# A change to a kernel

A Trainium2 kernel in raw Bass. Each change is traced through the code before it is run; then its result is given, and at the end why.

## The inputs

The reference program's inputs, by name, type and shape:

~~~text
x: float32 [6250, 128]
src: int32 [106250]
dst: int32 [106250]
edge_attr_64: float32 [106250, 64]
edge_weight: float32 [106250]
L0_gnn_W1: float32 [128, 192]
L0_gnn_b1: float32 [128]
L0_gnn_W2: float32 [128, 128]
L0_gnn_b2: float32 [128]
L0_gnn_Wih: float32 [384, 128]
L0_gnn_bih: float32 [384]
L0_gnn_Whh: float32 [384, 128]
L0_gnn_bhh: float32 [384]
L1_gnn_W: float32 [128, 128]
L1_gnn_bias: float32 [128]
L2_gnn_W: float32 [128, 128]
L2_gnn_b: float32 [128]
L2_gnn_prelu_w: float32 [1]
L3_gnn_W1: float32 [128, 256]
L3_gnn_b1: float32 [256]
L3_gnn_W2: float32 [256, 256]
L3_gnn_b2: float32 [256]
L3_gnn_W3: float32 [256, 128]
L3_gnn_b3: float32 [128]
~~~

## The kernel

This version passes the check below. Parts that the changes do not touch are left out, as marked.

~~~python
from contextlib import ExitStack
import concourse.bass as bass
from concourse import mybir
P = 128
N = 6250
E = 106250
FD = 128
ED = 64
HID = 256
NB = (N + P - 1) // P
NP = NB * P
TS = 16
STEPS = -(-E // (P * TS))
T = STEPS * TS
TR = -(-T // P) * P
TH = 4
W = 64
# ... lines 18 to 20 left out
CB = 7
CHUNKS = NB // CB
EPS = 1e-5
VT = 20
NK = (NB + 1) // 2
NV = 5
SUBS = -(-NK // 2)
HALF = 7
SORT_AT = 4
STAGES = 3
GB = 4
GROUPS = -(-NB // GB)
CHK = 7
CHKS = NB // CHK
LOWS = (16, 24)
LAP = 4 * GB * P
PER_GROUP = 17
EARLY_BY, LATE_BY = 1, 18
FAR = 1e6
assert CHUNKS * CB == NB and CHKS * CHK == NB and E <= T * P and HS * TH == T and HS % 2 == 0
# ... lines 41 to 46 stand in the diff
AX = mybir.AxisListType
def free_at_first(eng, *sems):
    for sem in sems:
        eng.sem_inc(sem, 1)
class Chain:
    def __init__(self, eng, sem):
        self.eng, self.sem, self.n = eng, sem, 0
# ... lines 54 to 57 left out
def wait_apart(eng, sem, value, passed):
    eng.wait_ge(sem, value)
    eng.sem_inc(passed, 1)
def taken_by(eng, sem, value):
    eng.wait_ge(sem, value)
    eng.sem_clear(sem)
# ... lines 64 to 71 left out
def reg_loop(eng, n, body):
    with eng.Fori(0, n) as i:
        body(i)
def build(nc, a, out):
    with ExitStack() as ctx:
        def sb(name, shape, dt=F32, c=ctx):
            return c.enter_context(nc.sbuf_tensor(name, shape, dt))
# ... lines 79 to 81 left out
        def sem(name):
            phase_sems.append(nc.alloc_semaphore(name=name))
            return phase_sems[-1]
# ... lines 85 to 89 left out
        p_table = nc.dram_tensor("p_table", [NP, FD], F32).ap()
        tables = [nc.dram_tensor(f"x_table{i}", [NP, 3 * FD], BF16).ap() for i in range(2)]
        tables += [nc.dram_tensor("x_table2", [NP, FD], F32).ap()]
# ... lines 93 to 99 stand in the diff
        iota_row = sb("iota_row", [P, P])
        iota_blk = sb("iota_blk", [P, NB])
        ident = sb("ident", [P, P])
# ... lines 103 to 154 left out
        with ExitStack() as c:
# ... lines 156 to 177 left out
            with nc.Block() as block:
                @block.sync
                def _(sp):
# ... lines 181 to 187 left out
                    for to, name in loads:
                        sp.dma_start(to[:], a[name]).then_inc(weights_in, 16)
# ... lines 190 to 243 left out
                def _(pe):
# ... lines 245 to 250 left out
                    mm.then_inc(rep_done, 1)
# ... lines 252 to 257 left out
        with ExitStack() as c:
# ... lines 259 to 263 left out
            with nc.Block() as block:
                @block.sync
                def _(sp):
# ... lines 267 to 273 left out
                    sp.wait_ge(left_zero, 16 * (2 * NP // (2 * P)))
                @block.tensor
                def _(pe):
                    pe.wait_ge(xt_in, 16)
                    for q, (j, n) in enumerate(PG):
# ... lines 279 to 283 left out
                        mm.then_inc(p_mul, 1)
# ... lines 285 to 291 left out
        with ExitStack() as c:
# ... lines 293 to 314 left out
            slots = sb("slots", [P, 2, NV + 1, NK + 1], BF16, c)
            source = sb("source", [P, 2, NK + 1], F32, c)
            hot_s = sb("hot_s", [P, 2, 2 * HALF, 2 * P], BF16, c)
            arena = rows_a[:].bitcast(BF16)
            hot_d = arena[:, 0:4 * P * HALF].rearrange("p (h k c) -> p h k c", h=2, c=P)
            hot_w = arena[:, 4 * P * HALF:16 * P * HALF].rearrange("p (h v k c) -> p h v k c", h=2, v=3, c=P)
            ring = x_room[:, 0:RING * TH * FD].rearrange("p (q e) -> p q e", q=RING)
# ... lines 322 to 328 stand in the diff
            self_c = sb("self_c", [P, NB], F32, c)
            self_w = sb("self_w", [P, NB], F32, c)
            deg_left = sb("deg_left", [P, NB, 3], F32, c)
# ... lines 332 to 334 left out
            ps_deg = ps("ps_deg", [P, 512], c)
            ps_mat = ps("ps_mat", [P, 3, 512], c)
# ... lines 337 to 341 left out
            hots_ready, filled, evicted = sem("hots_ready"), sem("filled"), sem("evicted")
# ... lines 343 to 346 left out
            staged_out = [sem(f"staged_out{q}") for q in range(STAGES)]
            rec_ready, rec_out = sem("rec_ready"), sem("rec_out")
            count_ready, counted = sem("count_ready"), sem("counted")
# ... lines 350 to 358 stand in the diff
                return min(u, NARROW) * NK + max(u - NARROW, 0) * (NK + 6)
            def stores(n):
                return 1 if n // SUBS < NARROW else 3
            def place(u, s):
                if u < NARROW:
                    return None if s % 2 else u * (SUBS // 2 + 1) + s // 2
# ... lines 365 to 373 left out
            def sub_pairs(s):
                return [k for k in (2 * s, 2 * s + 1) if k < NK]
            def sub_cols(s):
                return min(4 * P, NP - s * 4 * P)
# ... lines 378 to 380 left out
            with nc.Block() as block:
                @block.vector
                def _(dve):
# ... lines 384 to 442 left out
                    def sort_out(u):
                        dve.wait_ge(sorted_, u + 1)
                        found = ps_sort[:, 0:NV * (NK + 1)].rearrange("p (v k) -> p v k", v=NV)
                        V.tensor_copy(slots[:, u % 2, 0:NV, :], found).then_inc(slots_ready, 1)
# ... lines 447 to 453 left out
                    def one_hots(u, h):
# ... lines 455 to 459 left out
                        for j, k in enumerate(range(ks.start, min(ks.stop, NK))):
                            if u and k % 2 == 0:
                                dve.wait_ge(filled, fill_of(u - 1, k // 2, 2) + 1)
# ... lines 463 to 465 left out
                        if u:
                            dve.wait_ge(filled, fills_of_batch(u - 1, h))
# ... lines 468 to 473 left out
                        for v in range(3):
                            V.tensor_tensor(hot_w[:, h, v, 0:n, :], hot_d[:, h, 0:n, :],
                                            per_row(slots[:, u % 2, 2 + v, ks], P), ALU.mult).then_inc(hots_ready, 1)
# ... lines 477 to 485 left out
                    def add_sums(i):
# ... lines 487 to 492 left out
                        V.tensor_tensor(to[1], to[1], pa[:, W:2 * W], ALU.add).then_inc(added, 1)
# ... lines 494 to 519 left out
                    dve.wait_ge(filled, fills_before(NB) + 1)
# ... lines 521 to 573 left out
                    dve.sem_inc(rec_ready, 1)
# ... lines 575 to 583 left out
                def _(pe):
                    def ranks(u):
# ... lines 586 to 590 left out
                        for t in range(VT - 1):
                            mm = nc.tensor.matmul(at[:, t + 1:VT, :], ones_b[:],
                                                  in_pair[:, t:t + 1, 0:NK].to_broadcast([P, VT - 1 - t, NK]),
                                                  start=False, stop=(t == VT - 2))
                        mm.then_inc(ranked, 1)
                    def sort(u):
                        pe.wait_ge(lots_ready, 2 * u + 2)
                        for t in range(VT):
                            mm = nc.tensor.matmul(ps_sort[:, 0:NV * (NK + 1)], at_rank[:, :, t],
                                                  spread[:, t].rearrange("p v k -> p (v k)"),
                                                  start=(t == 0), stop=(t == VT - 1))
                        mm.then_inc(sorted_, 1)
                    def blocks(n):
                        u, s = divmod(n, SUBS)
                        m, j0 = batch_of(n)
                        h = m % 2
                        pe.wait_ge(hots_ready, hots_before(u + 1) if h else
                                   hots_before(u) + 2 * HALF + (0 if u < NARROW else 3))
# ... lines 609 to 647 stand in the diff
                        pe.wait_ge(edge_in[i % 2], 16 * (i // 2 + 1))
                        if j >= 2:
                            pe.wait_ge(pre_done, j - 1)
                        for t in range(TH):
                            mm = nc.tensor.matmul(pm[:, j % 2, t * FD:(t + 1) * FD],
                                                  edge[:, i % 2, (h * TH + t) * P:(h * TH + t + 1) * P], w1eT[:],
                                                  start=True, stop=True)
                        mm.then_inc(edge_mul, 1)
                    def sum_part(i):
# ... lines 657 to 660 left out
                        for h in range(2):
                            j = 2 * i + h
                            for t in range(TH):
                                mm = nc.tensor.matmul(pa[:, h * W:(h + 1) * W], msg[:, j % 4, t * FD:(t + 1) * FD],
                                                      hot[:, j % 4, t, :], start=(t == 0), stop=(t == TH - 1))
                        mm.then_inc(step_sum, 1)
# ... lines 667 to 689 left out
                    nc.tensor.matmul(ps_deg[:, 0:DEG], zero[:, 0:P], zero[:, 0:DEG], start=False, stop=True).then_inc(filled, 1)
# ... lines 691 to 693 left out
                def _(act):
                    for n in range(UN):
                        (u, s), q = divmod(n, SUBS), n % STAGES
# ... lines 697 to 714 stand in the diff
                                act.wait_ge(pre_done, e + 1)
                                nc.scalar.activation(msg[:, e % 4], msg[:, e % 4], ACT.Relu).then_inc(msg_done, 1)
                @block.gpsimd
# ... lines 718 to 727 left out
                def _(sp):
# ... lines 729 to 733 left out
                    edges(0)
                    edges(1)
                    for n in range(UN):
# ... lines 737 to 745 stand in the diff
                            edges(e // 2 + 1)
                    for q in range(STAGES):
                        sp.wait_ge(staged_out[q], 16 * sum(stores(i) for i in range(q, UN, STAGES)))
                    sp.wait_ge(rec_ready, 1)
                    sp.dma_start(left_rec, rec).then_inc(rec_out, 16)
                    sp.wait_ge(rec_out, 16)
            clear_sems()
            with ExitStack() as c2:
                rec_t = sb("rec_t", [P, 8], F32, c2)
# ... lines 755 to 758 left out
                rest_in, rest_go, rest_rows, rest_edge = sem("rest_in"), sem("rest_go"), sem("rest_rows"), sem("rest_edge")
                rest_hot, rest_mul, rest_msg, rest_used = sem("rest_hot"), sem("rest_mul"), sem("rest_msg"), sem("rest_used")
# ... lines 761 to 763 left out
                def rest_loop(eng, a_tile, at_start, at_end):
                    rounds = eng.value_load(left_i[0:1, 1:2], min_val=1, max_val=NB)
                    tiles = eng.value_load(left_i[0:1, 3:4], min_val=1, max_val=T)
                    def a_round(v):
                        at_start(v)
                        reg_loop(eng, tiles, lambda t: a_tile(v, t))
                        at_end(v)
# ... lines 771 to 773 left out
                with nc.Block() as block:
                    @block.sync
                    def _(sp):
                        def a_tile(v, t):
                            taken_by(sp, rest_used, 1)
                            sp.dma_start(rec_t[:], left_rec[:, bass.ds(t, 1), :].rearrange("p t q -> p (t q)")
                                         ).then_inc(rest_in, 16)
                            sp.dma_start(edge1[:], a["edge_feat"][:, bass.ds(t * P, P)]).then_inc(rest_edge, 16)
                        rest_loop(sp, a_tile, nothing, nothing)
                    @block.gpsimd
                    def _(pool):
                        def a_tile(v, t):
                            taken_by(pool, rest_go, 1)
                            pool.sem_inc(passed2, 1)
                            pool.indirect_dma_start(row1[:], None, p_table,
                                                    bass.IndirectOffsetOnAxis(rec_t[:, 0:1].bitcast(U32), 0)
                                                    ).then_inc(rest_rows, 16)
                            taken_gathered(pool, rest_rows, 16)
                            pool.sem_inc(rest_got, 1)
                        rest_loop(pool, a_tile, nothing, nothing)
                    @block.tensor
                    def _(pe):
# ... lines 796 to 800 left out
                        def a_tile(v, t):
                            taken_by(pe, rest_edge, 16)
                            nc.tensor.matmul(pm[:, 0, 0:FD], edge1[:], w1eT[:], start=True, stop=True).then_inc(rest_mul, 1)
                            taken_by(pe, rest_hot, 3)
                            taken_by(pe, rest_msg, 1)
                            nc.tensor.matmul(ps_deg[:, 0:1], hot2[:, 0, :], ones[:, 0:1], start=False, stop=False)
                            nc.tensor.matmul(ps_deg[:, 1:2], hot2[:, 0, :], rec_t[:, 7:8], start=False, stop=False)
                            nc.tensor.matmul(ps_deg[:, 2:3], hot2[:, 2, :], ones[:, 0:1], start=False, stop=False)
                            nc.tensor.matmul(pa[:, 0:P], row1[:], hot2[:, 1, :], start=False, stop=False).then_inc(rest_used, 1)
# ... lines 810 to 819 left out
                    def _(dve):
# ... lines 821 to 823 left out
                        def a_tile(v, t):
                            taken_by(dve, rest_in, 16)
                            dve.sem_inc(rest_go, 1)
                            V.tensor_tensor(near[:], rec_t[:, 2:5], iota_blk[:, bass.ds(v, 1)].to_broadcast([P, 3]),
                                            ALU.subtract).then_inc(rest_near, 1)
                            taken_by(dve, rest_near, 1)
                            for q in range(3):
                                V.tensor_scalar(hot2[:, q, :], iota_row[:], near[:, q:q + 1], None,
                                                ALU.is_equal).then_inc(rest_hot, 1)
                            taken_by(dve, rest_got, 1)
                            taken_by(dve, rest_mul, 1)
                            V.tensor_tensor(row1[:], row1[:], pm[:, 0, 0:FD], ALU.add).then_inc(rest_near, 1)
                            taken_by(dve, rest_near, 1)
                            V.tensor_scalar(row1[:], row1[:], 0.0, None, ALU.max).then_inc(rest_msg, 1)
                        def at_end(v):
# ... lines 839 to 842 left out
                            V.tensor_tensor(to, to, pa[:, 0:P], ALU.add).then_inc(rest_near, 1)
                            taken_by(dve, rest_near, 2)
                            dve.sem_inc(rest_read, 1)
# ... lines 846 to 869 left out
        with ExitStack() as c:
# ... lines 871 to 883 left out
            with nc.Block() as block:
                @block.tensor
                def _(pe):
                    for n in range(NB):
# ... lines 888 to 890 left out
                        if b == 0:
                            pe.wait_ge(xt_in[ch % 2], 16 * (ch // 2 + 1))
# ... lines 893 to 904 left out
                def _(act):
                    for ch in range(CHUNKS):
# ... lines 907 to 912 left out
                        nc.scalar.activation(t1[:, :, 0:FD], y2[:, ch % 2], ACT.Square).then_inc(act_out, 1)
# ... lines 914 to 916 left out
                def _(sp):
# ... lines 918 to 920 left out
                    for ch in range(CHUNKS + 2):
                        if ch < CHUNKS:
                            if ch >= 2:
                                sp.wait_ge(conv_done, (ch - 1) * CB)
                            sp.dma_start(x_t[:, ch % 2], a["x_feat"][:, ch * CB * P:(ch + 1) * CB * P]
                                         ).then_inc(xt_in[ch % 2], 16)
                        if ch >= 2:
                            js = slice((ch - 2) * CB, (ch - 1) * CB)
                            sp.wait_ge(rows_ready, ch - 1)
                            sp.dma_start(tables[0].rearrange("(b p) c -> p b c", p=P)[:, js, :], triples[:, js, :]
                                         ).then_inc(rows_out[ch % 2], 16)
# ... lines 932 to 936 left out
                def _(dve):
# ... lines 938 to 943 left out
                    for ch in range(CHUNKS):
# ... lines 945 to 954 left out
                        dve.wait_ge(conv_read, (ch + 1) * CB)
# ... lines 956 to 960 left out
                        dve.sem_inc(act_in, 1)
# ... lines 962 to 985 left out
                        V.tensor_copy(planes[:, 2, js, :], rest).then_inc(rows_ready, 1)
                        dve.wait_ge(rows_ready, ch + 1)
# ... lines 988 to 992 left out
        def layer(name, kind, K, Fo, given, mats, self_n, dis_in, bias, dis_out, wts, table, table_out, made, stored, slots,
# ... lines 994 to 1026 left out
            fwd_before = [sum(has_fwd[:p]) * CHKS + (ch if has_fwd[p] else 0) for p in range(len(products)) for ch in range(CHKS)]
# ... lines 1028 to 1041 left out
            if lows == 1:
                for g, n in zip(tasks, starts):
                    if g * GB < low_n:
                        assert sum(len(js) for js in beside[:n]) < PER_GROUP * (g + LAP // (GB * P)) - EARLY_BY
            FINISH = 1 if kind in ("hidden", "hidden2") else 2
            RL = 3 if two else 4
            HL = 2 if two else 4
            pas = 1 if two else 3
# ... lines 1050 to 1056 stand in the diff
                left = sb(f"left_{name}", [P, lefts, K, GB * P], F32, c)
                diag = sb(f"diag_{name}", [P, 2, GB, P], F32, c)
                own = None if exact else sb(f"own_{name}", [P, 2, GB, P], F32, c)
                ys = 1 if kind in ("hidden", "hidden2") else 2
                y2 = sb(f"y_{name}", [P, ys, GB, Fo], F32, c)
                t1 = None if kind in ("hidden", "hidden2") else sb(f"t1_{name}", [P, GB, Fo], F32, c)
# ... lines 1063 to 1069 left out
                rec_t = sb(f"rec_{name}", [P, 8], F32, c)
# ... lines 1071 to 1073 left out
                rest_s = sums_room[:, 0:wide].rearrange("p (k c) -> p k c", c=P)
# ... lines 1075 to 1079 left out
                po = ps(f"po_{name}", [P, 2, K, 512], c)
                pcs = 1 if exact and kind != "last" else 2
                pc = ps(f"pc_{name}", [P, pcs, Fo * GB], c)
                pw = ps(f"pw_{name}", [P, 512], c) if two else None
                pl = ps(f"pl_{name}", [P, 512], c)
# ... lines 1085 to 1090 stand in the diff
                conv_done, conv_read = sem(f"conv_done_{name}"), sem(f"conv_read_{name}")
                y_ready, turned, turned_read, wide_done = (sem(f"y_ready_{name}"), sem(f"turned_{name}"),
                                                           sem(f"turned_read_{name}"), sem(f"wide_done_{name}"))
# ... lines 1094 to 1098 left out
                rest_in, rest_rows, rest_near, rest_hot = (sem(f"rest_in_{name}"), sem(f"rest_rows_{name}"),
                                                           sem(f"rest_near_{name}"), sem(f"rest_hot_{name}"))
                rest_used, rest_round, rest_read, rest_out = (sem(f"rest_used_{name}"), sem(f"rest_round_{name}"),
                                                              sem(f"rest_read_{name}"), sem(f"rest_out_{name}"))
                rest_go, rest_got, rest_keep, rest_free = (sem(f"rest_go_{name}"), sem(f"rest_got_{name}"),
# ... lines 1104 to 1108 left out
                EARLY = 2 if exact else CHKS + 1
                assert exact or sum(len(js) for js in beside[:EARLY - 1]) <= RL
                def blocks_in(g):
                    return min(GB, NB - g * GB)
# ... lines 1113 to 1116 left out
                def rest_counts(eng):
                    rounds = eng.value_load(left_i[0:1, 0:1], min_val=1, max_val=NB)
                    tiles = eng.value_load(left_i[0:1, 2:3], min_val=1, max_val=T)
                    return rounds, tiles
# ... lines 1121 to 1124 left out
                with nc.Block() as block:
                    @block.sync
                    def _(sp):
                        for p, g in enumerate(products):
                            nb = blocks_in(g)
                            for ch in range(CHKS):
                                n = p * CHKS + ch
                                if has_fwd[p]:
                                    m = fwd_before[n]
                                    q = m % slots
                                    if m >= slots:
                                        sp.wait_ge(chunk_used, fwd_chunks[m - slots] + 1)
                                    sp.dma_start(mat[:, q, 0:nb].rearrange("p d s c -> p d (s c)"),
                                                 mats[0][g * GB:g * GB + nb, :, ch * CHK * P:(ch + 1) * CHK * P].rearrange(
# ... lines 1139 to 1151 stand in the diff
                            rounds, tiles = rest_counts(pool)
                            def a_round(v):
                                def a_tile(t):
                                    taken_by(pool, rest_go, 1)
                                    pool.sem_inc(passed, 1)
                                    for q in range(kinds):
                                        at = kinds - 1 - q
                                        pool.indirect_dma_start(
                                            row2[:, q, :], None, table,
                                            bass.IndirectOffsetOnAxis(rec_t[:, at:at + 1].bitcast(U32), 0)
                                        ).then_inc(rest_rows, 16)
                                    taken_gathered(pool, rest_rows, 16 * kinds)
                                    pool.sem_inc(rest_got, 1)
                                reg_loop(pool, tiles, a_tile)
                            reg_loop(pool, rounds, a_round)
                        def rows_of_step(j):
                            if j >= RL:
                                wait_apart(pool, planes_ready if exact else step_sum, j - RL + 1, passed)
# ... lines 1170 to 1181 left out
                    def _(pe):
                        free_at_first(pe, rest_used)
                        def rest():
                            rounds, tiles = rest_counts(pe)
                            def a_round(v):
                                def a_tile(t):
                                    taken_by(pe, rest_got, 1)
                                    taken_by(pe, rest_hot, kinds)
                                    for q in range(kinds):
                                        for k in range(row_n // P):
                                            o = k if exact else 0
                                            mm = nc.tensor.matmul(pl[:, o * P:(o + 1) * P], row2[:, q, k * P:(k + 1) * P],
                                                                  hot2[:, q, :], start=False, stop=False)
                                    mm.then_inc(rest_used, 1)
                                taken_by(pe, rest_read, 1)
                                nc.tensor.matmul(pl[:, 0:wide], zero[:, 0:P], zero[:, 0:wide], start=True, stop=False)
                                reg_loop(pe, tiles, a_tile)
                                nc.tensor.matmul(pl[:, 0:wide], zero[:, 0:P], zero[:, 0:wide], start=False,
                                                 stop=True).then_inc(rest_round, 1)
                            reg_loop(pe, rounds, a_round)
                            taken_by(pe, rest_read, 1)
                        def half_step(j):
# ... lines 1204 to 1210 left out
                            for k in range(K):
                                for t in range(TH):
                                    for v in range(3):
                                        rows = split[:, j % 2, v, t, k * P:(k + 1) * P] if exact else ring[:, j % RL, t, v * P:(v + 1) * P]
                                        mm = nc.tensor.matmul(pa[:, j % pas, k * W:(k + 1) * W], rows, hot[:, j % HL, t, :],
                                                              start=(t == 0 and v == 0), stop=(t == TH - 1 and v == 2))
                            mm.then_inc(step_sum, 1)
                        def chunk(n):
                            p, ch = divmod(n, CHKS)
                            g = products[p]
                            steps = steps_at(n)
                            after = [((i + 1) * CHK) // (len(steps) + 1) for i in range(len(steps))]
# ... lines 1223 to 1229 stand in the diff
                                pe.wait_ge(mat_in[m % slots], 16 * (m // slots + 1))
                            if ch == 0 and p >= 2:
                                pe.wait_ge(taken, sum(at < n for at in starts))
                            for j in range(CHK):
                                s = ch * CHK + j
# ... lines 1235 to 1241 stand in the diff
                                            po[:, p % 2, k, 0:nb * P].rearrange("p (d c) -> p d c", c=P),
                                            rows[:, s, k * P:(k + 1) * P], cols,
                                            start=(s == 0 and q == 0), stop=False)
                                if j == CHK - 1:
                                    mm.then_inc(chunk_used, 1)
# ... lines 1247 to 1249 left out
                        def own_part(f, b, alone):
# ... lines 1251 to 1255 left out
                            for k in range(K):
                                for d in range(nb):
                                    rows = given[:, g * GB + d, k * P:(k + 1) * P] if exact else own[:, f % 2, d, :]
                                    mm = nc.tensor.matmul(po[:, b, k, d * P:(d + 1) * P], rows, diag[:, f % 2, d, :],
                                                          start=alone, stop=(alone or d == nb - 1))
                            mm.then_inc(summed, 1)
                        def conv(f):
# ... lines 1263 to 1275 left out
                            mm.then_inc(conv_done, 1)
                        def turn(f):
                            pe.wait_ge(y_ready, f + 1)
                            for k in range(2):
                                for d in range(blocks_in(tasks[f])):
                                    mm = nc.tensor.transpose(pc[:, 0, (k * GB + d) * P:(k * GB + d + 1) * P],
                                                             y2[:, f % ys, d, k * P:(k + 1) * P], ident[:])
                            mm.then_inc(turned, 1)
                        def widths(f):
# ... lines 1285 to 1287 left out
                            for d in range(blocks_in(tasks[f])):
                                for k in range(2):
                                    mm = nc.tensor.matmul(pw[:, d * P:(d + 1) * P], y_t[:, k, d * P:(d + 1) * P],
                                                          l3w3[:, k, :], start=(k == 0), stop=(k == 1))
                            mm.then_inc(wide_done, 1)
                        for n in range(ENDS):
                            p, ch = divmod(n, CHKS)
# ... lines 1295 to 1305 left out
                            for f, at in enumerate(starts):
                                if at == n + 1 and at % CHKS in LATER:
                                    own_part(f, (p - 1) % 2, True)
                            if p < len(products) and ch == CHKS - 1:
                                own_part(starts.index(n + 1 + FIRST), p % 2, False)
                    @block.scalar
                    def _(act):
                        rounds, tiles = rest_counts(act)
                        free_at_first(act, rest_free)
                        def a_round(v):
                            def a_tile(t):
                                taken_by(act, rest_used, 1)
                                act.dma_start(rec_t[:], left_rec[:, bass.ds(t, 1), :].rearrange("p t q -> p (t q)")
                                              ).then_inc(rest_in, 16)
                            reg_loop(act, tiles, a_tile)
                            taken_by(act, rest_keep, 1)
                            act.dma_start(left_sum[:, 0:K, bass.ds(v * P, P)], rest_s).then_inc(rest_out, 16)
                            taken_by(act, rest_out, 16)
                            act.sem_inc(rest_free, 1)
                        reg_loop(act, rounds, a_round)
                        def load_left(f):
                            g = tasks[f]
                            nb = blocks_in(g)
                            if f >= lefts:
                                act.wait_ge(taken, f - lefts + 1)
                            act.dma_start(left[:, f % lefts, :, 0:nb * P], left_sum[:, 0:K, g * GB * P:(g * GB + nb) * P]
                                          ).then_inc(left_in[f % 2], 16)
                        def high(j):
# ... lines 1334 to 1336 left out
                            for t in range(TH):
                                part = nc.scalar.activation(split[:, j % 2, 0, t, :], ring[:, j % RL, t, :], ACT.Copy,
                                                            scale=low_weight[:, j * TH + t:j * TH + t + 1])
                            part.then_inc(high_ready, 1)
                        def mid(j):
                            act.wait_ge(high_off, j + 1)
                            nc.scalar.copy(split[:, j % 2, 1], ring[:, j % RL]).then_inc(mid_ready, 1)
                        def store(f):
# ... lines 1345 to 1347 left out
                            if kind == "last":
                                if nb * P + g * GB * P <= N:
                                    act.dma_start(out[g * GB * P:(g * GB + nb) * P, :].rearrange("(b p) f -> p b f", p=P),
                                                  x[:, js, :]).then_inc(rows_out[f % 2], 16)
                                else:
                                    act.dma_start(out[g * GB * P:N, :], x[0:N - g * GB * P, g * GB, :]
                                                  ).then_inc(rows_out[f % 2], 16)
# ... lines 1355 to 1366 stand in the diff
                                if exact and j + 2 < low_js:
                                    high(j + 2)
                            for f, piece in at_task(n):
                                nb = blocks_in(tasks[f])
                                if piece == 0 and f + 1 < TASKS:
                                    load_left(f + 1)
# ... lines 1373 to 1390 left out
                    def _(dve):
                        chain = Chain(dve, d_dve)
                        V = nc.vector
                        def rest():
                            rounds, tiles = rest_counts(dve)
                            free_at_first(dve, rest_read)
                            def a_round(v):
                                def a_tile(t):
                                    taken_by(dve, rest_in, 16)
                                    dve.sem_inc(rest_go, 1)
                                    V.tensor_tensor(near[:, 0:kinds], rec_t[:, near_at:near_at + kinds],
                                                    iota_blk[:, bass.ds(v, 1)].to_broadcast([P, kinds]),
                                                    ALU.subtract).then_inc(rest_near, 1)
                                    taken_by(dve, rest_near, 1)
                                    for q in range(kinds):
                                        V.tensor_scalar(hot2[:, q, :], iota_row[:], near[:, q:q + 1],
                                                        rec_t[:, 7:8] if weighted else 1.0,
                                                        ALU.is_equal, ALU.mult).then_inc(rest_hot, 1)
                                reg_loop(dve, tiles, a_tile)
                                taken_by(dve, rest_round, 1)
                                taken_by(dve, rest_free, 1)
                                V.tensor_copy(rest_s, pl[:, 0:wide].rearrange("p (k c) -> p k c", c=P)).then_inc(rest_near, 1)
                                taken_by(dve, rest_near, 1)
                                dve.sem_inc(rest_read, 1)
                                dve.sem_inc(rest_keep, 1)
                            reg_loop(dve, rounds, a_round)
# ... lines 1417 to 1422 left out
                        def off_high(j):
                            dve.wait_ge(high_ready, j + 1)
                            for t in range(TH):
                                row = ring[:, j % RL, t, :]
                                part = V.scalar_tensor_tensor(out=row, in0=row, scalar=low_weight[:, j * TH + t:j * TH + t + 1],
                                                              in1=split[:, j % 2, 0, t, :], op0=ALU.mult, op1=ALU.subtract)
                            part.then_inc(high_off, 1)
# ... lines 1430 to 1433 left out
                        def add_sums(j):
# ... lines 1435 to 1438 left out
                            to = acc[:, :, bass.ds(at, W)]
                            V.tensor_tensor(to, to, pa[:, j % pas, 0:K * W].rearrange("p (k c) -> p k c", c=W),
                                            ALU.add).then_inc(added, 1)
                        def own_rows(f):
# ... lines 1443 to 1447 left out
                            if not exact:
                                mark = V.tensor_tensor(own[:, f % 2, 0:nb, :], x[:, js, :], per_row(dis_in[:, js], FD), ALU.mult)
                            mark.then_inc(self_ready, 1)
                        def add_rev(n):
# ... lines 1452 to 1460 stand in the diff
                            nb = blocks_in(g)
                            dve.wait_ge(summed, f + 1)
# ... lines 1463 to 1635 left out
~~~

## The check

Each version is built for the chip and then run in the instruction-level simulator with its race detector on. The run must end, and the outputs must be finite and agree with the reference within bounds. A version can fail by a data race, a semaphore race, a deadlock, NaN or inf, wrong values, a read of memory that it has not written, or a refusal by the build. The simulator fills memory that was never written with NaN and refuses most reads of bytes that still belong to an earlier tile.

## Change 1, to the kernel above

~~~diff
--- before.py
+++ after.py
@@ -41,6 +41,7 @@
 F32 = mybir.dt.float32
 BF16 = mybir.dt.bfloat16
 I32 = mybir.dt.int32
+U8 = mybir.dt.uint8
 U32 = mybir.dt.uint32
 ALU = mybir.AluOpType
 ACT = mybir.ActivationFunctionType
@@ -93,7 +94,7 @@
         h_table = nc.dram_tensor("h_table", [NP, HID], F32).ap()
         m_table = nc.dram_tensor("m_table", [NP, FD], F32).ap()
         counts_fwd = nc.dram_tensor("counts_fwd", [NB, P, NP], BF16).ap()
-        counts_rev = nc.dram_tensor("counts_rev", [NB, P, NP], BF16).ap()
+        counts_rev = nc.dram_tensor("counts_rev", [GROUPS, P, NB, GB * P], U8).ap()
         weights_fwd = nc.dram_tensor("weights_fwd", [NB, P, NP], F32).ap()
         left_rec = nc.dram_tensor("left_rec", [P, T, 8], F32).ap()
         left_sum = nc.dram_tensor("left_sum", [P, 2, NP], F32).ap()
@@ -322,7 +323,8 @@
             msg = x_room[:, RING * TH * FD:(RING + 4) * TH * FD].rearrange("p (q e) -> p q e", q=4)
             edge = rows_a[0:ED + 1, 8 * P * HALF:8 * P * HALF + 4 * TH * P].rearrange("p (h e) -> p h e", h=2)
             hot = sb("hot", [P, 4, TH, W], F32, c)
-            st_cnt = sb("st_cnt", [P, STAGES, 2, 4 * P], BF16, c)
+            st_fwd = sb("st_fwd", [P, STAGES, 4 * P], BF16, c)
+            st_rev = sb("st_rev", [P, STAGES, 4 * P], U8, c)
             st_wt = sb("st_wt", [P, STAGES, 4 * P], F32, c)
             deg_in = sb("deg_in", [P, NB, 4], F32, c)
             deg_out = sb("deg_out", [P, NB], F32, c)
@@ -350,9 +352,9 @@
             UN = NB * SUBS
             NARROW = LOWS[0]
             def fills_before(u):
-                return min(u, NARROW) * SUBS + max(u - NARROW, 0) * (NK + SUBS)
+                return min(u, NARROW) * SUBS + max(u - NARROW, 0) * 3 * SUBS
             def fill_of(u, s, part):
-                return fills_before(u) + (s if u < NARROW else 3 * s + min(part, len(sub_pairs(s))))
+                return fills_before(u) + (s if u < NARROW else 3 * s + part)
             def fills_of_batch(u, h):
                 return fill_of(u, HALF, 0) if h == 0 else fills_before(u + 1)
             def hots_before(u):
@@ -609,39 +611,44 @@
                         pe.wait_ge(hot_d_ready, m + 1)
                         if s == 0:
                             pe.wait_ge(slots_ready, 2 * u + 2)
-                        for j, k in enumerate(sub_pairs(s)):
-                            f = fill_of(u, s, j)
+                        pairs = [(j, k, [q for q in range(2) if 2 * k + q < NB]) for j, k in enumerate(sub_pairs(s))]
+                        def bank(part):
+                            f = fill_of(u, s, part)
                             if f >= 3:
                                 pe.wait_ge(evicted, f - 2)
-                            b = f % 3
-                            rev_at = 2 * P * j if u < NARROW else 2 * P
+                            return ps_mat[:, f % 3, :]
+                        def outward(j, k, q):
+                            return nc.tensor.matmul(ps_deg[:, 2 * k + q:2 * k + q + 1], hot_s[:, h, j0 + j, q * P:(q + 1) * P],
+                                                    slots[:, u % 2, NV, k:k + 1], start=False, stop=False)
+                        if u >= NARROW:
+                            to = bank(0)
+                            for j, k, halves in pairs:
+                                for q in halves:
+                                    nc.tensor.matmul(to[:, (2 * j + q) * P:(2 * j + q + 1) * P],
+                                                     hot_s[:, h, j0 + j, q * P:(q + 1) * P], hot_d[:, h, j0 + j, :],
+                                                     start=True, stop=True)
+                                    mm = outward(j, k, q)
+                            mm.then_inc(filled, 1)
+                        to = bank(1)
+                        for j, k, halves in pairs:
+                            if u < NARROW:
+                                for q in halves:
+                                    outward(j, k, q)
                             rows = hot_d[:, h, j0 + j, :]
-                            halves = [q for q in range(2) if 2 * k + q < NB]
-                            for q in halves:
-                                half = hot_s[:, h, j0 + j, q * P:(q + 1) * P]
-                                if u >= NARROW:
-                                    nc.tensor.matmul(ps_mat[:, b, q * P:(q + 1) * P], half, rows, start=True, stop=True)
-                                nc.tensor.matmul(ps_deg[:, 2 * k + q:2 * k + q + 1], half, slots[:, u % 2, NV, k:k + 1],
-                                                 start=False, stop=False)
-                            nc.tensor.matmul(ps_mat[:, b, rev_at:rev_at + len(halves) * P], rows,
+                            nc.tensor.matmul(to[:, 2 * P * j:(2 * j + len(halves)) * P], rows,
                                              hot_s[:, h, j0 + j, 0:len(halves) * P], start=True, stop=True)
                             mm = nc.tensor.matmul(ps_deg[:, 64 + 4 * u:68 + 4 * u], rows, slots[:, u % 2, 2:NV + 1, k],
                                                   start=False, stop=False)
-                            if u >= NARROW:
-                                mm.then_inc(filled, 1)
+                        mm.then_inc(filled, 1)
                         if u < NARROW:
-                            mm.then_inc(filled, 1)
                             return
-                        f = fill_of(u, s, 2)
-                        if f >= 3:
-                            pe.wait_ge(evicted, f - 2)
-                        for j, k in enumerate(sub_pairs(s)):
-                            for q in range(2):
-                                if 2 * k + q < NB:
-                                    half = hot_s[:, h, j0 + j, q * P:(q + 1) * P]
-                                    for v in range(3):
-                                        mm = nc.tensor.matmul(ps_mat[:, f % 3, (2 * j + q) * P:(2 * j + q + 1) * P], half,
-                                                              hot_w[:, h, v, j0 + j, :], start=(v == 0), stop=(v == 2))
+                        to = bank(2)
+                        for j, k, halves in pairs:
+                            for q in halves:
+                                for v in range(3):
+                                    mm = nc.tensor.matmul(to[:, (2 * j + q) * P:(2 * j + q + 1) * P],
+                                                          hot_s[:, h, j0 + j, q * P:(q + 1) * P],
+                                                          hot_w[:, h, v, j0 + j, :], start=(v == 0), stop=(v == 2))
                         mm.then_inc(filled, 1)
                     def edge_part(j):
                         i, h = divmod(j, 2)
@@ -697,18 +704,12 @@
                         w = sub_cols(s)
                         if n >= STAGES:
                             act.wait_ge(staged_out[q], 16 * sum(stores(i) for i in range(q, n, STAGES)))
-                        for j, k in enumerate(sub_pairs(s)):
-                            f = fill_of(u, s, j)
-                            if u < NARROW:
-                                break
+                        for part, stage in enumerate((st_fwd, st_rev, st_wt)):
+                            if u < NARROW and part != 1:
+                                continue
+                            f = fill_of(u, s, part)
                             act.wait_ge(filled, f + 1)
-                            n_col = min(2 * P, NP - k * 2 * P)
-                            nc.scalar.copy(st_cnt[:, q, :, j * 2 * P:j * 2 * P + n_col], ps_mat[:, f % 3, :].rearrange(
-                                "p (d c) -> p d c", d=2)[:, :, 0:n_col]).then_inc(evicted, 1)
-                        f = fill_of(u, s, 2)
-                        act.wait_ge(filled, f + 1)
-                        to = st_cnt[:, q, 1, 0:w] if u < NARROW else st_wt[:, q, 0:w]
-                        nc.scalar.copy(to, ps_mat[:, f % 3, 0:w]).then_inc(evicted, 1)
+                            nc.scalar.copy(stage[:, q, 0:w], ps_mat[:, f % 3, 0:w]).then_inc(evicted, 1)
                         if place(u, s) is not None:
                             e = behind(place(u, s), 4, 6)
                             if e is not None and e < HS:
@@ -737,9 +738,9 @@
                         (u, s), q = divmod(n, SUBS), n % STAGES
                         cols = slice(s * 4 * P, s * 4 * P + sub_cols(s))
                         sp.wait_ge(evicted, fill_of(u, s, 2) + 1)
-                        sp.dma_start(counts_rev[u, :, cols], st_cnt[:, q, 1, 0:sub_cols(s)]).then_inc(staged_out[q], 16)
+                        sp.dma_start(counts_rev[s, :, u, 0:sub_cols(s)], st_rev[:, q, 0:sub_cols(s)]).then_inc(staged_out[q], 16)
                         if u >= NARROW:
-                            sp.dma_start(counts_fwd[u, :, cols], st_cnt[:, q, 0, 0:sub_cols(s)]).then_inc(staged_out[q], 16)
+                            sp.dma_start(counts_fwd[u, :, cols], st_fwd[:, q, 0:sub_cols(s)]).then_inc(staged_out[q], 16)
                             sp.dma_start(weights_fwd[u, :, cols], st_wt[:, q, 0:sub_cols(s)]).then_inc(staged_out[q], 16)
                         e = at_place.get(place(u, s))
                         if e is not None and e >= 2 and e % 2 == 0 and e // 2 + 1 < HS // 2:
@@ -1050,7 +1051,8 @@
             with ExitStack() as c:
                 mat = sb(f"mat_{name}", [P, slots, GB, CHK, P], MDT, c)
                 REVS = 3
-                rev = sb(f"rev_{name}", [P, REVS, CHK, GB * P], BF16, c) if both else None
+                rev8 = sb(f"rev8_{name}", [P, REVS, CHK, GB * P], U8, c) if both else None
+                rev = sb(f"rev_{name}", [P, 2, CHK, GB * P], BF16, c) if both else None
                 once = 1 if exact else 2
                 sums = sb(f"sums_{name}", [P, once, K, GB * P], F32, c)
                 lefts = 1 if two else 2
@@ -1085,6 +1087,7 @@
                 pa = pl[:].unsqueeze(1) if two else ps(f"pa_{name}", [P, pas, 512], c)
                 mat_in = [sem(f"mat_in_{name}{q}") for q in range(slots)]
                 rev_in = [sem(f"rev_in_{name}{q}") for q in range(REVS)]
+                rev_wide = sem(f"rev_wide_{name}")
                 summed, chunk_ready, chunk_used = sem(f"summed_{name}"), sem(f"chunk_ready_{name}"), sem(f"chunk_used_{name}")
                 self_ready, taken = sem(f"self_ready_{name}"), sem(f"taken_{name}")
                 left_in = [sem(f"left_in_{name}{q}") for q in range(2)]
@@ -1139,13 +1142,9 @@
                                                      "d p m -> p d m")).then_inc(mat_in[q], 16)
                                 if both:
                                     if n >= REVS:
-                                        if has_fwd[(n - REVS) // CHKS]:
-                                            sp.wait_ge(chunk_ready, fwd_before[n - REVS] + 1)
-                                        else:
-                                            sp.wait_ge(chunk_used, n - REVS + 1)
-                                    sp.dma_start(rev[:, n % REVS, :, 0:nb * P],
-                                                 mats[1][ch * CHK:(ch + 1) * CHK, :, g * GB * P:(g * GB + nb) * P].rearrange(
-                                                     "s p m -> p s m")).then_inc(rev_in[n % REVS], 16)
+                                        sp.wait_ge(rev_wide, n - REVS + 1)
+                                    sp.dma_start(rev8[:, n % REVS, :, 0:nb * P], mats[1][g, :, ch * CHK:(ch + 1) * CHK, 0:nb * P]
+                                                 ).then_inc(rev_in[n % REVS], 16)
                     @block.gpsimd
                     def _(pool):
                         def rest():
@@ -1223,7 +1222,7 @@
                             nb = blocks_in(g)
                             m = fwd_before[n]
                             if not has_fwd[p]:
-                                pe.wait_ge(rev_in[n % REVS], 16 * (n // REVS + 1))
+                                pe.wait_ge(rev_wide, n + 1)
                             elif both:
                                 pe.wait_ge(chunk_ready, m + 1)
                             else:
@@ -1235,7 +1234,7 @@
                                 if has_fwd[p]:
                                     cols = mat[:, m % slots, 0:nb, j, :]
                                 else:
-                                    cols = rev[:, n % REVS, j, 0:nb * P].rearrange("p (d c) -> p d c", c=P)
+                                    cols = rev[:, n % 2, j, 0:nb * P].rearrange("p (d c) -> p d c", c=P)
                                 for k in range(K):
                                     for q, rows in enumerate(stats):
                                         mm = nc.tensor.matmul(
@@ -1355,12 +1354,26 @@
                             else:
                                 act.dma_start(table_out.rearrange("(b p) c -> p b c", p=P)[:, js, :], stored[:, js, :]
                                               ).then_inc(rows_out[f % 2], 16)
+                        def widen(n):
+                            act.wait_ge(rev_in[n % REVS], 16 * (n // REVS + 1))
+                            if n >= 2:
+                                if has_fwd[(n - 2) // CHKS]:
+                                    act.wait_ge(chunk_ready, fwd_before[n - 2] + 1)
+                                else:
+                                    act.wait_ge(chunk_used, n - 1)
+                            cols = blocks_in(products[n // CHKS]) * P
+                            nc.scalar.copy(rev[:, n % 2, :, 0:cols], rev8[:, n % REVS, :, 0:cols]).then_inc(rev_wide, 1)
                         load_left(0)
+                        if both:
+                            widen(0)
+                            widen(1)
                         if exact:
                             high(0)
                             mid(0)
                             high(1)
                         for n in range(ENDS):
+                            if both and n + 2 < len(products) * CHKS:
+                                widen(n + 2)
                             for j in steps_at(n):
                                 if exact and j + 1 < low_js:
                                     mid(j + 1)
@@ -1452,9 +1465,9 @@
                             nb = blocks_in(products[n // CHKS])
                             m = fwd_before[n]
                             dve.wait_ge(mat_in[m % slots], 16 * (m // slots + 1))
-                            dve.wait_ge(rev_in[n % REVS], 16 * (n // REVS + 1))
+                            dve.wait_ge(rev_wide, n + 1)
                             to = mat[:, m % slots, 0:nb]
-                            V.tensor_tensor(to, to, rev[:, n % REVS, :, 0:nb * P].rearrange("p s (d c) -> p d s c", c=P),
+                            V.tensor_tensor(to, to, rev[:, n % 2, :, 0:nb * P].rearrange("p s (d c) -> p d s c", c=P),
                                             ALU.add).then_inc(chunk_ready, 1)
                         def take(f, b):
                             g = tasks[f]
~~~

### Trace

**Step 1. Hunks in order.**
- U8 dtype alias.
- `counts_rev` becomes `[GROUPS, P, NB, GB * P]` in U8.
- `st_cnt` is split into `st_fwd` (BF16) and `st_rev` (U8).
- `fills_before` and `fill_of` now give three fills per sub when u >= NARROW.
- PE `blocks` is rewritten over `ps_mat` banks f % 3, with `filled`, `evicted` and `ps_deg`.
- ACT eviction is one copy per part.
- SP stores go to `counts_rev[s, :, u, ...]`.
- Layer: `rev8` has 3 U8 slots, `rev` has 2 BF16 slots, and there is a semaphore `rev_wide`.
- SP loads `rev8` and waits on `rev_wide`.
- PE waits on `rev_wide` and reads `rev[:, n % 2]`.
- ACT gains `widen(n)`, two calls before its loop and one per trip.
- DVE `add_rev` waits on `rev_wide` and reads `rev[:, n % 2]`.

**Step 2. Constants.** NB = 49, NP = 6272, NK = 25, SUBS = 13, GROUPS = 13, NARROW = 16, CHKS = 7. Sub s covers pairs 2s and 2s+1, which are blocks 4s to 4s+3, exactly group s. Sub 12 has the pair k = 24 with half q = 0 only, since block 49 does not exist, and `sub_cols(12)` = 128.

**Step 3. Do the fill numbers agree on PE, ACT and DVE?** For u = 0, s = 0..12, f = 0..12, with one `filled` each. For u = 16, `fills_before` = 208, so s = 0 gives 208, 209, 210, and s = 12 gives 244, 245, 246. `fills_before(17)` = 247 follows. PE increments `filled` after part 0, part 1 and part 2, also for s = 12. The total is 208 + 33 * 39 = 1495, and the final `ps_deg` matmul adds one, which meets `dve.wait_ge(filled, fills_before(NB) + 1)`. ACT increments `evicted` once per fill in the same order: part 1 only when narrow, else 0, 1, 2. The counts agree.

**Step 4. Can a bank be overwritten early?** Fill f uses bank f % 3 after `evicted` >= f - 2, which says that fill f - 3 was copied. For f = 208 the wait is 206, which covers fill 205, the previous user of bank 1. Closed by `pe.wait_ge(evicted, f - 2)`.

**Step 5. Does `start=True` on packed columns spoil neighbours?** The Trainium skill's PSUM page says that first_mm clears bits over the bank, not data. Parts 0 and 1 have single-matmul groups. Part 2 finishes its three v before the next column range. `ps_deg` lies in its own bank and stays with `start=False`. Each half still gets one `outward`, in both branches. No loss.

**Step 6. Are all evicted columns written?** Full subs fill 512 columns in each part; sub 12 writes 0:128 and ACT reads w = 128. Yes.

**Step 7. Staging.** `stores(n)` is 1 or 3 and SP issues 1 or 3 DMAs on `staged_out[q]`. ACT waits on the full sum before reusing q. `sp.wait_ge(evicted, fill_of(u, s, 2) + 1)` covers all three parts. The one-hot reuse wait also uses part 2, the last fill. Small edge counts are exact in U8 and in BF16. The copies start from PSUM on ACT and write SBUF, which is permitted.

**Step 8. The DRAM layout.** The old element (block u, row p, column 512g + c) is now `[g, p, u, c]`. The load `mats[1][g, :, ch*7:(ch+1)*7, 0:nb*P]` gives [128, 7, nb*128], matching `rev8[:, slot, :, 0:nb*P]`. For g = 12, nb = 1 and only columns 0:128 are read, which were stored. All 49 u are stored. The printed lines show no other reader.

**Step 9. Space.** The stage buffers shrink from 6144 to 4608 bytes. In a layer with `both`, 21504 becomes 10752 + 14336 = 25088, growth of 3584 bytes per partition. The whole sum cannot be formed from the printed lines.

**Step 10. Slot reuse of `rev8` and `rev`.** The load of n = 3 waits for `rev_wide` >= 1, so widen(0) has read slot 0. widen(2) overwrites `rev` slot 0 after `chunk_ready` >= fwd_before[0] + 1, or `chunk_used` >= 1. These are DVE's add of chunk 0 or the last matmul of PE's chunk 0, whichever reads it. A middle trip, n = 30, waits for chunk 28 likewise. Readers wait for `rev_wide` >= n + 1. No race there.

**Step 11. Does ACT reach widen(0) in time?** Until now ACT fed no chunk. Now the chain is: PE `chunk(0)` waits for `rev_wide` >= 1, or for `chunk_ready` >= 1, whose `add_rev` waits for `rev_wide` >= 1. Only `widen` on ACT increments it. ACT's program order is `rest_counts(act)`, `reg_loop(act, rounds, a_round)`, then the definitions, `load_left(0)`, and only then `widen(0)`. ACT therefore completes its entire rest loop first.

**Step 12. What does that loop need?** `rounds` and `tiles` are at least 1 (`min_val=1`). The first `taken_by(act, rest_used, 1)` is met by PE's `free_at_first`. Then `taken_by(act, rest_keep, 1)` needs DVE, which first does `taken_by(dve, rest_round, 1)`. `rest_round` comes from the closing matmul inside PE's `rest()`. ACT leaves only after PE has run `rest()`.

**Step 13. Where does PE run `rest()`?** On PE, DVE and Pool it is a function called later; the call sites are in lines left out. The printed `EARLY = 2 if exact else CHKS + 1` and `assert exact or sum(len(js) for js in beside[:EARLY - 1]) <= RL` bear on it. The assert bounds the half steps of the first seven chunks by the RL ring slots. That is the need if Pool gathers those rows and then turns to `rest()`, with PE doing seven chunks beside them first. The value 2 for `exact` fits too, since exact half steps need `high` and `mid`, which ACT issues after its rest loop. So for the non-exact layers, which are the BF16 count layers where `both` makes sense, PE appears to do chunks 0 to 6 before `rest()`.

**Step 14. The cycle.** PE waits in `chunk(0)` on `rev_wide` or `chunk_ready`. `rev_wide` waits for ACT's widen(0). ACT waits on `rest_keep`, which waits on `rest_round`, which waits on PE's `rest()` behind `chunk(0)`. Nothing moves. If PE's `rest()` stood before `chunk(0)`, this cycle through PE's `chunk(0)` would be absent; only the unseen call lines could show that.

**Step 15. Later trips.** In trip n ACT's widen(n + 2) waits for chunk n before the trip's steps and pieces. With `exact` this could bar `mid(j + 1)`, yet `exact` uses one F32 matrix and not `both`. Otherwise DVE's place for `add_rev` is left out. `n + 2 < len(products) * CHKS` emits each index once.

**Step 16. Weighing.** Sorting, layout, counts and slot reuse all close. The new dependency of the earliest chunks on ACT, queued behind the rest loop, is the one fault met, and it would stop the first layer with `both` on every schedule. Remaining doubt lies in the unseen call place of `rest()` and in the space total. The forecast is a deadlock.

Verdict before the run: it deadlocks (chance of passing: 27 in 100).

### Result

The version deadlocked.

~~~text
DeadlockException: Deadlock detected!
simulate(): machine quiescent with 41 timeline(s) still parked — deadlock:
  core 0 I-38789: parked on SemWait { wait: SyncWait { sync_type: semaphore, id: 109, ant_name: Some("chunk_used_l1"), wait_mode: sem_ge_imm, wait_value: Some(1), wait_reg: None }, receive_overhead_ns: 0 }
  core 0 I-39163: parked on SemWait { wait: SyncWait { sync_type: semaphore, id: 141, ant_name: Some("rest_go_l1"), wait_mode: sem_ge_imm, wait_value: Some(1), wait_reg: None }, receive_overhead_ns: 8 }
  core 0 I-40093: parked on SemWait { wait: SyncWait { sync_type: semaphore, id: 108, ant_name: Some("chunk_ready_l1"), wait_mode: sem_ge_imm, wait_value: Some(1), wait_reg: None }, receive_overhead_ns: 29 }
~~~

## Trying a fix

Steps 11 to 14 found this fault. PE's chunk(0) is parked on `chunk_ready_l1` >= 1, SP's matrix load on `chunk_used_l1` >= 1, and Pool, already in its rest loop, on `rest_go_l1` >= 1; the message prints three of 41 timelines. A repair can supply the early widened chunks before ACT's rest loop.

~~~diff
--- before.py
+++ after.py
@@ -1310,4 +1310,16 @@
                     @block.scalar
                     def _(act):
+                        def widen(n):
+                            act.wait_ge(rev_in[n % REVS], 16 * (n // REVS + 1))
+                            if n >= 2:
+                                if has_fwd[(n - 2) // CHKS]:
+                                    act.wait_ge(chunk_ready, fwd_before[n - 2] + 1)
+                                else:
+                                    act.wait_ge(chunk_used, n - 1)
+                            cols = blocks_in(products[n // CHKS]) * P
+                            nc.scalar.copy(rev[:, n % 2, :, 0:cols], rev8[:, n % REVS, :, 0:cols]).then_inc(rev_wide, 1)
+                        widened = EARLY + 1 if both else 0
+                        for n in range(widened):
+                            widen(n)
                         rounds, tiles = rest_counts(act)
                         free_at_first(act, rest_free)
@@ -1355,17 +1367,5 @@
                                 act.dma_start(table_out.rearrange("(b p) c -> p b c", p=P)[:, js, :], stored[:, js, :]
                                               ).then_inc(rows_out[f % 2], 16)
-                        def widen(n):
-                            act.wait_ge(rev_in[n % REVS], 16 * (n // REVS + 1))
-                            if n >= 2:
-                                if has_fwd[(n - 2) // CHKS]:
-                                    act.wait_ge(chunk_ready, fwd_before[n - 2] + 1)
-                                else:
-                                    act.wait_ge(chunk_used, n - 1)
-                            cols = blocks_in(products[n // CHKS]) * P
-                            nc.scalar.copy(rev[:, n % 2, :, 0:cols], rev8[:, n % REVS, :, 0:cols]).then_inc(rev_wide, 1)
                         load_left(0)
-                        if both:
-                            widen(0)
-                            widen(1)
                         if exact:
                             high(0)
@@ -1373,5 +1373,5 @@
                             high(1)
                         for n in range(ENDS):
-                            if both and n + 2 < len(products) * CHKS:
+                            if both and widened <= n + 2 < len(products) * CHKS:
                                 widen(n + 2)
                             for j in steps_at(n):
~~~

`EARLY` is 8 without `exact`, so ACT widens chunks 0 to 8 first. The last of these needs only chunk 6 finished, which PE and DVE likely reach before their own `rest()`. Later trips continue with chunk 9, so each index occurs once. The risk is the unseen place of `rest()`: a run of nine fits only if DVE adds seven to nine chunks before it. A later wait between ACT's pieces and PE's chunks may also have been hidden. Chance of passing: 60 in 100.

The patched version passed the check.

The run confirms that widening before ACT's rest loop cures the fault; the patched version was not run on a chip. `EARLY + 1` rests on a guess at left-out call lines. The forecast's "needs only chunk 6 finished" is false: `widen(8)` also waits for `rev_in`, SP's load of chunk 8. That SP is the one parked on `chunk_used_l1` is likely, not printed. The patch gives up starting ACT's rest loop earlier, beside those chunks.

## Why change 1 failed

Each engine runs its own stream in order, so a wait holds back everything behind it, and `widen(0)` stood behind ACT's rest loop. In the kernel before the change the same ACT rest loop stood first, but the add waited on `rev_in`, raised by SP's own load, so early chunks did not need ACT. The waits are real semaphore waits, so a chip would hang too; not run.

The trace in hindsight. Steps 11 to 14 decided it, and they hold. Recounted: 1495 fills; stage buffers 6144 to 4608 bytes; layer buffers 21504 to 25088, growth 3584. Step 13 inferred the place of PE's `rest()` from `EARLY`. The deadlock and the patched version's pass bear out that early chunks come before it, but the exact trip stays unprinted. Step 14 names `rest_keep` as ACT's wait; it could be `rest_used` if `tiles` exceeds 1. Step 15's claim that `exact` excludes `both` rested on unprinted lines. Step 9's space doubt is settled: the build got through.

To carry over. When a stage of the main pipeline is moved onto another engine, read what that engine's stream runs first, and check that none of it waits, directly or through other engines, for work that can only come after the new stage's result.
